# A change to a kernel

A Trainium2 kernel in raw Bass. Each change is traced through the code before it is run; then its result is given, and at the end why.

## The inputs

From the reference program:

~~~python
kernel_name = 'mk_macaron_d1_jaxref_r2_d80416'
_drawn_inputs = setup_inputs
def setup_inputs(seed: int=0):
    np.random.seed(seed)
    _w = jnp.asarray
    def _L0_attn_setup():
        import jax, jax.numpy as jnp
        import numpy as np
        BSZ, T, D, N, R = (2, 1024, 1024, 16, 128)
        key = jax.random.key(seed)
        ks = jax.random.split(key, 5)
        x = jax.random.normal(ks[0], (BSZ, T, D), dtype=jnp.float32)
        W_xproj = jax.random.normal(ks[1], (R + 2 * N, D), dtype=jnp.float32) * 0.02
        W_dt = jax.random.normal(ks[2], (D, R), dtype=jnp.float32) * 0.02
        b_dt = jnp.exp(jax.random.uniform(ks[3], (D,), minval=np.log(0.001), maxval=np.log(0.1)).astype(jnp.float32))
        A_log = jax.random.normal(ks[4], (D, N), dtype=jnp.float32) * 0.01
        D_param = jnp.ones((D,), dtype=jnp.float32)
        return {'x': x, 'W_xproj': W_xproj, 'W_dt': W_dt, 'b_dt': b_dt, 'A_log': A_log, 'D_param': D_param}
    _L0_attn_in = _L0_attn_setup()
    def _L0_ffn_setup():
        import jax, jax.numpy as jnp
        import numpy as np
        TOPK = 4
        key = jax.random.key(seed)
        k_x, k_a, k_b, k_w, k_bias = jax.random.split(key, 5)
        b, s, h, j, a, r = (4, 1024, 1024, 1024, 64, 16)
        x = jax.random.normal(k_x, (b, s, h), dtype=jnp.float32)
        A = jax.random.normal(k_a, (a, r, h), dtype=jnp.float32) * 0.02
        B = jax.random.normal(k_b, (a, j, r), dtype=jnp.float32) * 0.02
        W = jax.random.normal(k_w, (j, h), dtype=jnp.float32) * 0.02
        bias = jax.random.normal(k_bias, (j,), dtype=jnp.float32) * 0.02
        return {'x': x, 'A': A, 'B': B, 'W': W, 'bias': bias}
    _L0_ffn_in = _L0_ffn_setup()
    _d = {'L0_attn_x': _L0_attn_in['x'], 'L0_attn_W_xproj': _L0_attn_in['W_xproj'], 'L0_attn_W_dt': _L0_attn_in['W_dt'], 'L0_attn_b_dt': _L0_attn_in['b_dt'], 'L0_attn_A_log': _L0_attn_in['A_log'], 'L0_attn_D_param': _L0_attn_in['D_param'], 'L0_ffn_A': _L0_ffn_in['A'], 'L0_ffn_B': _L0_ffn_in['B'], 'L0_ffn_W': _L0_ffn_in['W'], 'L0_ffn_bias': _L0_ffn_in['bias']}
    _x0 = _d['L0_attn_x']
    _d['L0_attn_x'] = jax.random.normal(jax.random.fold_in(jax.random.key(seed), 1), (2, 2048, 1024), dtype=_x0.dtype)
    del _x0
    return _d
def setup_inputs(seed=0):
    import zlib
    import numpy as np
    out = dict(_drawn_inputs(seed))
    spreads = {'L0_attn_D_param': (1.0, 0.2)}
    factors = {'L0_attn_b_dt': 5.578, 'L0_attn_A_log': 8.0, 'L0_ffn_A': 3.11, 'L0_ffn_bias': 3.66}
    for name, (base, spread) in spreads.items():
        noise = np.random.default_rng([zlib.crc32(name.encode()), seed]).standard_normal(out[name].shape)
        drawn = base * np.exp(spread * noise) if base else spread * noise
        out[name] = jnp.asarray(drawn.astype(out[name].dtype))
    for name, factor in factors.items():
        out[name] = (out[name] * factor).astype(out[name].dtype)
    return out
~~~

## The kernel

This version passes the check below. Parts that the changes do not touch are left out, as marked.

~~~python
import concourse.bass as bass
from concourse import mybir
from contextlib import ExitStack
P = 128
NG = 32
TOPK = 4
EPS = 1e-5
X_SCALE = 1024.0
V_SCALE = 2.0 ** -21
NH = 4
NPR = 3
NXT = 3
# ... lines 13 to 18 left out
        self.u, self.kind, self.p, self.h = u, kind, u % 2, u // 2
# ... lines 20 to 23 left out
        self.after = None
        self.f1s, self.f2s, self.z_end = 0, 0, 0
def plan(NF, NCH, KD):
    NSL = NCH * NG + 3
    slot_unit, first = {}, 0
    for u in range(SCAN0, SCAN1):
        last = (u + 1 - SCAN0) * (NCH * NG) // (SCAN1 - SCAN0)
# ... lines 31 to 44 left out
    f1_at = [a.u for a in us if a.kind == 1]
    for n in range(NSL):
        us[slot_unit[n][0]].slots.append(n)
    NTL = NCH * KD
    prev = (0, 0)
    for t in range(NTL):
# ... lines 51 to 54 left out
        if t % KD == 0:
            f = f1_at[4 * (t // KD) + 3]
# ... lines 57 to 60 left out
    for a, b in zip(us, us[1:] + [None]):
        a.after = b
        f1s += a.kind == 1
        f2s += a.kind == 2
# ... lines 65 to 67 left out
def build(nc, x, AT, BT, WT, bias, WxT, WdtT, b_dt, A_log, D_par, out):
    f32, f16, bf16, i32 = mybir.dt.float32, mybir.dt.float16, mybir.dt.bfloat16, mybir.dt.int32
    ALU, ACT, AX = mybir.AluOpType, mybir.ActivationFunctionType, mybir.AxisListType
    RMAX = bass.bass_isa.ReduceOp.max
    BSZ, T, D = x.shape
    KD = D // P
    R16 = 16
    NE = AT.shape[1] // R16
    NS = 16
    NN = 4
    NJ = P // NN
# ... lines 79 to 81 left out
    NF = NTOK // P
    CT = 4 * P
    NCH = NTOK // CT
    CB = NCH // BSZ
    HF = D // 2
    KB = KD // 2
    NGRP = NCH * NG
    x_r = x.rearrange("b t d -> (b t) d")
    out_r = out.rearrange("b t d -> (b t) d")
    x2_d = nc.dram_tensor("x2_scratch", (NTOK, D), f32, kind="Internal").ap()
    xnT_d = nc.dram_tensor("xnT_scratch", (NTOK, D), f32, kind="Internal").ap()
# ... lines 93 to 98 stand in the diff
    dr_u = dr_d.rearrange("(u p) t -> p u t", p=P)
    US = plan(NF, NCH, KD)
    ctx = ExitStack()
    with ctx:
        def sb(name, shape, dt=f32):
            return ctx.enter_context(nc.sbuf_tensor(name, shape, dt))
        def sem(name):
            return ctx.enter_context(nc.semaphore(name))
        wA = sb("wA", [P, 2, KD, D], f16)
        wB = sb("wB", [P, 2, KD, D], f16)
        wW = sb("wW", [P, 2, KD, D], f16)
        wx = sb("wx", [P, KD, NX])
        wdt = sb("wdt", [RX, D])
        mreg = sb("mreg", [P, (4 * NH + 4 * NPR + 8 + NXT + 3) * CT])
        o = 0
        Hr = mreg[:, o:o + 4 * NH * CT].rearrange("p (g s t) -> p g s t", g=NH, s=4); o += 4 * NH * CT
        Dr = mreg[:, o:o + 2 * NPR * CT].rearrange("p (s t) -> p s t", s=2 * NPR); o += 2 * NPR * CT
        Ur = mreg[:, o:o + 2 * NPR * CT].rearrange("p (s t) -> p s t", s=2 * NPR); o += 2 * NPR * CT
        Br = mreg[:, o:o + 4 * CT].rearrange("p (s t) -> p s t", s=4); o += 4 * CT
        Cr = mreg[:, o:o + 4 * CT].rearrange("p (s t) -> p s t", s=4); o += 4 * CT
# ... lines 119 to 125 stand in the diff
        auxs3 = auxs[:, :].rearrange("p (k t) -> p k t", k=KD)
        xT = sb("xT", [P, 2, KD, P], f16)
        sel = sb("sel", [P, D])
        sel3 = sel[:, :].rearrange("p (a r) -> p a r", r=R16)
        un = sel[:, :].bitcast(f16).rearrange("p (c a r) -> p c a r", c=2, r=R16)
# ... lines 131 to 136 stand in the diff
        onesb = sb("onesb", [P, P], bf16)
        idf = sb("idf", [P, P])
        idh = sb("idh", [P, P], f16)
        Em = sb("Em", [P, NJ])
        nA = sb("nA", [P, P])
        hst = sb("hst", [P, P])
        bdt = sb("bdt", [P, KD])
        Dp = sb("Dp", [P, KD])
        n2 = sb("n2", [P, NE + 4])
        n2m = sb("n2m", [P, NE + 4])
# ... lines 147 to 153 stand in the diff
        lnb = {n: {k: sb(f"{n}_{k}", [P, w]) for k, w in
                   (("st", 12), ("mv", 2), ("ve", 1), ("r0", 1), ("t", 1), ("r", 1), ("nm", 1))} for n in ("ln1", "ln2")}
        def pb(name, shape, dt=f32):
            return ctx.enter_context(nc.psum_tensor(name, shape, dt))
        pv = pb("pv", [P, 2, HF])
        po = pb("po", [P, 2, HF])
        pt = pb("pt", [P, HF])
        pA = pb("pA", [P, 2, CT])
        py = pb("py", [P, CT])
        pth = (pt[:, :].bitcast(f16), pv[:, 0, :].bitcast(f16))
        ptn = (pv[:, 0, :], pt[:, :])
        pj = pv[:, 0, :]
# ... lines 166 to 174 stand in the diff
        s_stx = [sem(f"s_stx{n}") for n in range(2)]
        s_stn = sem("s_stn"); s_stp = sem("s_stp"); s_std = sem("s_std")
        s_mv = sem("s_mv"); s_xn = sem("s_xn")
        s_xT = sem("s_xT"); s_xhi = sem("s_xhi"); s_xlo = sem("s_xlo")
        s_vec = sem("s_vec"); s_sq = sem("s_sq"); s_n2 = sem("s_n2"); s_mk = sem("s_mk"); s_gm = sem("s_gm")
        s_u = sem("s_u"); s_uT = sem("s_uT"); s_uc = sem("s_uc")
        s_out = sem("s_out"); s_res = sem("s_res")
        s_mv2 = sem("s_mv2"); s_xn2 = sem("s_xn2")
        s_nT = sem("s_nT"); s_nc = sem("s_nc"); s_pj = sem("s_pj"); s_pc = sem("s_pc")
        s_yT = sem("s_yT"); s_ya = sem("s_ya")
        s_ldr = sem("s_ldr")
        s_ldb = [sem(f"s_ldb{n}") for n in range(4)]; s_ldc = [sem(f"s_ldc{n}") for n in range(4)]
        s_ldt = [sem(f"s_ldt{n}") for n in range(NXT)]; s_sty = [sem(f"s_sty{n}") for n in range(NXT)]
        s_ldd = [sem(f"s_ldd{n}") for n in range(NPR)]; s_ldu = [sem(f"s_ldu{n}") for n in range(NPR)]
        s_z = sem("s_z"); s_l = sem("s_l"); s_du = sem("s_du"); s_dc = sem("s_dc")
        s_dA = sem("s_dA"); s_sc = sem("s_sc"); s_sv = sem("s_sv"); s_bm = sem("s_bm"); s_cm = sem("s_cm")
        s_e = sem("s_e"); s_y = sem("s_y")
        block = ctx.enter_context(nc.Block())
        def column(i):
            return 16 * (i // 16 % KD) + i % 16
        def slot_of(a, n):
            return a.slots[n] if n < len(a.slots) else None
        def blocks_in(a):
            groups = [g for g in a.slots if g < NGRP]
# ... lines 199 to 219 stand in the diff
                if b.kind == 2:
                    row = b.v * P
                    sp.wait_ge(s_out, a.u * 2 + 2)
                    for n in range(NXT):
                        sp.wait_ge(s_sty[n], 16 * len(range(n, (b.v // 4 + 1) * KD, NXT)))
                    src = yT_d[row:row + P, :].rearrange("p (k t) -> p k t", t=P)
                    sp.dma_start(auxy, src).then_inc(s_ldy, 16)
            def load_x(b, a):
                sp.wait_ge(s_stx[b.p], b.h * 16)
                sp.wait_ge(s_xn2, a.f1s - (a.kind == 1))
                row = (b.w if b.kind == 1 else b.v) * P
                sp.dma_start(xin[:, b.p, :], (x_r if b.kind == 1 else x2_d)[row:row + P, :]).then_inc(s_ldx[b.p], 16)
            def pair_of(t, what, h):
                rows = dd_d[(2 * t + what) * P:(2 * t + what + 1) * P, :].rearrange("(j s) t -> j (s t)", s=4)
                return rows[:, 2 * h * CT:2 * (h + 1) * CT].unsqueeze(1).broadcast_to([NJ, NN, 2 * CT])
# ... lines 235 to 246 left out
            def spread_b(q, g):
                sp.wait_ge(s_stp, 32 * (4 * q + 4))
                sp.wait_ge(s_bm, 2 * max(NG * q - 4 + g + 1, 0) if q else 0)
                src = bc_d[NN * g:NN * (g + 1), q * CT:(q + 1) * CT].unsqueeze(0).broadcast_to([NJ, NN, CT])
                sp.dma_start(Br[:, g, :], src).then_inc(s_ldb[g], 16)
            def spread_c(q, g):
                sp.wait_ge(s_stp, 32 * (4 * q + 4))
                sp.wait_ge(s_cm, NG * q - 4 + g + 1 if q else 0)
                src = bc_d[NS + NN * g:NS + NN * (g + 1), q * CT:(q + 1) * CT].unsqueeze(0).broadcast_to([NJ, NN, CT])
                sp.dma_start(Cr[:, g, :], src).then_inc(s_ldc[g], 16)
            def load_ranks(q):
                sp.wait_ge(s_stp, 32 * (4 * q + 4))
                sp.wait_ge(s_z, KD * q)
                sp.dma_start(pieces(drT), dr_u[:, 4 * q:4 * q + 4, :]).then_inc(s_ldr, 16)
            def load_tile(t):
                q, k = t // KD, t % KD
# ... lines 263 to 267 left out
            def store_tile(t):
                q, k = t // KD, t % KD
                sp.wait_ge(s_y, t + 1)
                sp.dma_start(yT_u[:, 4 * q:4 * q + 4, k, :], pieces(xt[:, t % NXT, :])).then_inc(s_sty[t % NXT], 16)
            def slot(a, n):
                G = slot_of(a, n)
# ... lines 274 to 289 left out
            def unit(l, a, b):
                late = l if l and l.kind == 1 else None
# ... lines 292 to 296 left out
                if late:
                    sp.wait_ge(s_nc, late.w * 2 + 2)
                    sp.dma_start(xnT_d[late.w * P:(late.w + 1) * P, :], auxs[:, :]).then_inc(s_stn, 16)
# ... lines 300 to 317 left out
                dst = (x2_d if a.kind == 1 else out_r)[(a.w if a.kind == 1 else a.v) * P:, :][0:P, :]
                sp.dma_start(dst, xin[:, a.p, :]).then_inc(s_stx[a.p], 16)
# ... lines 320 to 323 left out
            for l, a in zip([None] + US, US):
# ... lines 325 to 328 left out
        def _(pool):
            pool.memset(idf[:, :], 0.0).then_inc(s_idz, 1)
            pool.memset(idh[:, :], 0.0).then_inc(s_idz, 1)
            pool.wait_ge(s_idz, 2)
            for m in (idf, idh):
# ... lines 334 to 342 stand in the diff
                pool.wait_ge(s_ldb[g], 16 * (G // NG + 1))
                b = Br[:, g, :].unsqueeze(1)
                pair = [(2 * t + h) % NPR for h in range(2)]
                if g in (1, 2) and pair[0] < pair[1]:
                    u = Ur[:, 2 * pair[0]:2 * pair[0] + 4, :]
                    pool.tensor_tensor(Hr[:, G % NH, :, :], u, b.broadcast_to([P, 4, CT]), ALU.mult).then_inc(s_bm, 2)
                    return
                for h in range(2):
                    pool.wait_ge(s_ldu[pair[h]], 16 * ((2 * t + h) // NPR + 1))
                    u = Ur[:, 2 * pair[h]:2 * pair[h] + 2, :]
                    pool.tensor_tensor(Hr[:, G % NH, 2 * h:2 * h + 2, :], u, b.broadcast_to([P, 2, CT]),
                                       ALU.mult).then_inc(s_bm, 1)
            def times_c(G):
                g = G % 4
                pool.wait_ge(s_sv, G + 1)
# ... lines 358 to 363 stand in the diff
                if G + 2 < NGRP:
                    times_b(G + 2)
                times_c(G)
        @block.tensor
        def _(pe):
            pe.wait_ge(s_id, 3)
            def blocks(dst, src, sem_done, idt):
                for k in range(KB):
                    last = nc.tensor.transpose(dst[:, k * P:(k + 1) * P], src(k), idt)
                last.then_inc(sem_done, 1)
            def product(dst, lhs, w, nb, third, first, stop):
                if third < 2:
                    for k in range(third * KB, (third + 1) * KB):
                        for wb in range(2):
                            last = nc.tensor.matmul(dst, lhs[:, 0, k, :], w[:, wb, k, nb * HF:(nb + 1) * HF],
                                                    start=(first and k == 0 and wb == 0), stop=False)
                else:
                    for k in range(KD):
                        last = nc.tensor.matmul(dst, lhs[:, 1, k, :], w[:, 0, k, nb * HF:(nb + 1) * HF],
                                                start=False, stop=(stop and k == KD - 1))
                return last
            def norm_blocks(b, half):
                if half == 0:
                    pe.wait_ge(s_xn, b.u + 1)
                pe.wait_ge(s_uc, max(b.u * 2 - half, 0))
                blocks(ptn[half], lambda k: xn[:, (half * KB + k) * P:(half * KB + k + 1) * P], s_xT, idf[:, :])
            def y_blocks(b, half):
                if half == 0:
                    pe.wait_ge(s_ldy, b.v * 16 + 16)
# ... lines 393 to 398 stand in the diff
                    pe.wait_ge(s_xlo, b.u * 2 + (1 if third == 0 else 2))
                last = product(pv[:, nb, :], xT, wA, nb, third, True, True)
# ... lines 401 to 406 stand in the diff
                product(po[:, nb, :], xT, wW, nb, third, False, False)
            def routed_blocks(a, part):
                pe.wait_ge(s_u, a.u * 2 + 1 + part)
                for k in range(KD):
# ... lines 411 to 416 stand in the diff
                if third == 2:
                    last.then_inc(s_out, 1)
            def scan_blocks(l, half):
                if half == 0:
                    pe.wait_ge(s_xn2, l.w + 1)
                else:
# ... lines 423 to 428 stand in the diff
                    for k in range(KD):
                        last = nc.tensor.matmul(pj[:, n * P:(n + 1) * P], wx[:, k, col:col + P], auxs3[:, k, :],
                                                start=(k == 0), stop=(k == KD - 1))
                last.then_inc(s_pj, 1)
            def z(a, pos):
# ... lines 434 to 436 left out
                q, k = t // KD, t % KD
# ... lines 438 to 442 left out
            def states(a, n):
                G = slot_of(a, n)
# ... lines 445 to 451 left out
                for s in range(4):
                    last = nc.tensor.matmul(py[32 * s:32 * s + 32, :], Em[:, :], Hr[:, G % NH, s, :],
                                            start=(g == 0), stop=(g == 3), tile_position=(0, 32 * s))
                last.then_inc(s_e, 1)
            def unit(l, a, b):
                late = l if l and l.kind == 1 else None
                y = b if b and b.kind == 2 else None
# ... lines 459 to 501 left out
                if b:
                    experts(b, 0, 0)
                if b:
                    experts(b, 0, 1)
                if b:
                    experts(b, 0, 2)
                if b:
                    pe.wait_ge(s_dc, a.z_end)
                    experts(b, 1, 0)
                if b:
                    experts(b, 1, 1)
# ... lines 513 to 540 stand in the diff
                nc.scalar.activation(t["ve"][:, :], t["mv"][:, 1:2], ACT.Identity, bias=cst[:, 0:1])
                nc.scalar.activation(t["nm"][:, :], t["mv"][:, 0:1], ACT.Identity, scale=-1.0)
                act.drain()
                nc.scalar.activation(t["r0"][:, :], t["r0"][:, :], ACT.Exp, scale=-0.5)
                act.drain()
                nc.scalar.activation(t["t"][:, :], t["ve"][:, :], ACT.Identity, scale=t["r0"][:, :])
                act.drain()
                nc.scalar.activation(t["t"][:, :], t["t"][:, :], ACT.Identity, scale=t["r0"][:, :])
                act.drain()
                scale = X_SCALE if scale_col == 1 else 1.0
                nc.scalar.activation(t["t"][:, :], t["t"][:, :], ACT.Identity, scale=-0.5 * scale,
                                     bias=cst[:, scale_col:scale_col + 1])
                act.drain()
                nc.scalar.activation(t["r"][:, :], t["t"][:, :], ACT.Identity, scale=t["r0"][:, :])
                act.drain()
                nc.scalar.activation(t["nm"][:, :], t["nm"][:, :], ACT.Identity, scale=t["r"][:, :])
                act.drain()
# ... lines 558 to 560 left out
            def normed(b, nT):
                act.wait_ge(s_nT, nT)
                nc.scalar.activation(xn[:, :], xin[:, b.p, :], ACT.Identity, scale=lnb["ln1"]["r"][:, :],
                                     bias=lnb["ln1"]["nm"][:, :]).then_inc(s_xn, 1)
            def high(b, half):
                act.wait_ge(s_xT, b.u * 2 + 1 + half)
                nc.scalar.activation(xT[:, 0, half * KB:(half + 1) * KB, :].rearrange("p k t -> p (k t)"), ptn[half],
                                     ACT.Copy).then_inc(s_xhi, 1)
            def squares(b, nb):
                act.wait_ge(s_vec, b.u * 2 + 1 + nb)
                if nb == 0:
                    act.wait_ge(s_uT, b.u * 2)
                nc.scalar.activation(sel[:, nb * HF:(nb + 1) * HF], pv[:, nb, :], ACT.Square).then_inc(s_sq, 1)
            def chosen(a):
                act.wait_ge(s_n2, a.u + 1)
                nc.scalar.activation(mask[:, :], n2m[:, 0:NE], ACT.Relu, scale=-1.0).then_inc(s_mk, 1)
            def routed_copy(a, part, y_done):
                act.wait_ge(s_uT, a.u * 2 + 1 + part)
                if part == 0:
                    act.wait_ge(s_yT, 2 * y_done)
                nc.scalar.activation(uT[:, part, :, :].rearrange("p k t -> p (k t)"), pth[part], ACT.Copy).then_inc(s_uc, 1)
            def normed2(a, xT_done):
# ... lines 583 to 585 left out
                nc.scalar.activation(xn[:, :], xin[:, a.p, :], ACT.Identity, scale=lnb["ln2"]["r"][:, :],
                                     bias=lnb["ln2"]["nm"][:, :]).then_inc(s_xn2, 1)
            def scan_input_copies(l, half):
# ... lines 589 to 591 left out
                nc.scalar.activation(auxs[:, half * HF:(half + 1) * HF], pt[:, :], ACT.Copy).then_inc(s_nc, 1)
            def projection_copies(l):
# ... lines 594 to 597 left out
                act.drain().then_inc(s_pc, 1)
            def magnitudes(a, pos):
# ... lines 600 to 602 left out
                k = t % KD
                act.wait_ge(s_z, t + 1)
                act.wait_ge(s_std, 32 * t)
                nc.scalar.activation(dd[:, 0, :], pz, ACT.Abs, bias=bdt[:, k:k + 1])
                nc.scalar.activation(dd[:, 1, :], pz, ACT.Relu, bias=bdt[:, k:k + 1])
            def softplus(a, pos):
# ... lines 609 to 611 left out
                act.drain()
                nc.scalar.activation(dd[:, 0, :], dd[:, 0, :], ACT.Exp, scale=-1.0)
                act.drain()
                nc.scalar.activation(pz, dd[:, 0, :], ACT.Ln, bias=1.0).then_inc(s_l, 1)
# ... lines 616 to 627 left out
            def decay(i):
# ... lines 629 to 634 left out
                nc.scalar.activation(pA[:, i % 2, :], Dr[:, 2 * (n % NPR) + i % 2, :], ACT.Exp, scale=nA[:, c:c + 1]).then_inc(s_dA, 1)
            def unit(l, a, b):
                late = l if l and l.kind == 1 else None
                first, count = blocks_in(a)
                def decays(lo, hi):
                    for i in range(lo, hi):
                        if count and i < count + 2:
                            decay(first + i)
                if a.u == SCAN0:
# ... lines 644 to 650 stand in the diff
                decays(2, 4)
                if late:
                    scan_input_copies(late, 1)
                decays(4, 5)
                magnitudes(a, 0)
# ... lines 656 to 662 left out
                routed_copy(a, 0, a.f2s + (b is not None and b.kind == 2))
# ... lines 664 to 669 left out
                if b:
                    normed(b, 2 * (a.f1s - (a.kind == 1)))
# ... lines 672 to 688 left out
                if a.kind == 1:
                    normed2(a, a.u * 2 + 4)
                decays(19, 20)
                if b:
                    squares(b, 0)
                decays(20, 22)
            act.wait_ge(s_eps, 1)
            prepare(US[0])
# ... lines 697 to 703 stand in the diff
        def _(dve):
            V = nc.vector
            V.memset(sc[:, :], 0.0)
            V.memset(brow[:, :], 0.0)
            V.memset(n2[:, NE:NE + 4], -1.0)
            V.memset(cst[:, 3:4], 0.0)
# ... lines 710 to 723 stand in the diff
                dve.drain()
                V.reciprocal(sc[:, 9:10], sc[:, 8:9])
# ... lines 726 to 779 stand in the diff
                    V.bn_stats(t["st"][:, 6 * n:6 * n + 6], src[:, n * HF:(n + 1) * HF])
                dve.drain()
                V.bn_aggr(t["mv"][:, :], t["st"][:, :]).then_inc(s_done, 1)
            def add_y(b, half):
                if half == 0:
                    dve.wait_ge(s_ldx[b.p], b.h * 16 + 16)
                dve.wait_ge(s_yT, b.v * 2 + 1 + half)
                dst = xin[:, b.p, half * HF:(half + 1) * HF]
                V.tensor_tensor(dst, pt[:, :], dst, ALU.add).then_inc(s_ya, 1)
            def unit_stats(b):
                if b.kind == 1:
                    dve.wait_ge(s_ldx[b.p], b.h * 16 + 16)
                else:
                    dve.drain()
                dve.wait_ge(s_xn, b.u)
                stats("ln1", xin[:, b.p, :], s_mv)
            def low_part(b, half):
                dve.wait_ge(s_xhi, b.u * 2 + 1 + half)
                hi = xT[:, 0, half * KB:(half + 1) * KB, :].rearrange("p k t -> p (k t)")
                lo = xT[:, 1, half * KB:(half + 1) * KB, :].rearrange("p k t -> p (k t)")
                V.tensor_tensor(lo, ptn[half], hi, ALU.subtract).then_inc(s_xlo, 1)
            def sums(a, nb):
                dve.wait_ge(s_sq, a.u * 2 + 1 + nb)
                V.tensor_reduce(n2[:, nb * NE // 2:(nb + 1) * NE // 2], sel3[:, nb * NE // 2:(nb + 1) * NE // 2, :],
                                AX.X, ALU.add)
            def choose(a):
                sums(a, 1)
                dve.drain()
                V.max(top[:, :], n2[:, 0:NE])
                dve.drain()
                V.memset(top[:, TOPK:8], -1.0)
                dve.drain()
                dve.wait_ge(s_mk, a.u)
                V.match_replace(out=n2m[:, :], in_to_replace=top[:, :], in_values=n2[:, :], imm_value=-1.0).then_inc(s_n2, 1)
            def gather(a):
                mask_b = mask[:, :].unsqueeze(2).broadcast_to([P, NE, R16])
                dve.wait_ge(s_mk, a.u + 1)
                V.tensor_tensor(sel3, pv[:, :, :].rearrange("p b (a r) -> p (b a) r", r=R16), mask_b,
                                ALU.mult).then_inc(s_gm, 1)
                dve.drain()
                V.tensor_reduce(pvs, sel[:, :].rearrange("p (a r) -> p r a", r=R16), AX.X, ALU.add)
                dve.drain()
                V.tensor_scalar(vh0[:, :], pvs, V_SCALE, None, ALU.mult)
                V.scalar_tensor_tensor(un[:, 0, :, :], mask_b, V_SCALE, pvs.unsqueeze(1).broadcast_to([P, NE, R16]),
                                       ALU.mult, ALU.mult).then_inc(s_u, 1)
                dve.drain()
                V.scalar_tensor_tensor(pvl, pvs, V_SCALE, vh0[:, :], ALU.mult, ALU.subtract)
                dve.drain()
                V.tensor_tensor(un[:, 1, :, :], mask_b, pvl.unsqueeze(1).broadcast_to([P, NE, R16]), ALU.mult).then_inc(s_u, 1)
            def result(a, nb):
                dve.wait_ge(s_out, a.u * 2 + 1 + nb)
                dst = xin[:, a.p, nb * HF:(nb + 1) * HF]
                V.scalar_tensor_tensor(dst, po[:, nb, :], sc[:, 3:4], dst, ALU.mult, ALU.add).then_inc(s_res, 1)
            def delta(a, pos):
# ... lines 834 to 837 left out
                V.tensor_tensor(pz, pz, dd[:, 1, :], ALU.add)
                dve.drain()
                dve.wait_ge(s_ldt[t % NXT], 16 * (t // NXT + 1))
                V.tensor_tensor(dd[:, 1, :], pz, xt[:, t % NXT, :], ALU.mult).then_inc(s_du, 1)
            def scan(i):
# ... lines 843 to 849 left out
                V.tensor_tensor_scan(h, pA[:, i % 2, :], h, before, ALU.mult, ALU.add).then_inc(s_sc, 1)
                if s == 3:
                    dve.drain()
                    V.tensor_reduce(hst[:, c - 3:c + 1], Hr[:, G % NH, :, CT - 1:CT], AX.X, ALU.add).then_inc(s_sv, 1)
            def sum_up(a, n):
# ... lines 855 to 859 left out
                V.scalar_tensor_tensor(xt[:, t % NXT, :], xt[:, t % NXT, :], Dp[:, t % KD:t % KD + 1], py[:, :],
                                       ALU.mult, ALU.add).then_inc(s_y, 1)
            def unit(l, a, b):
# ... lines 863 to 873 left out
                if b and b.kind == 2:
                    add_y(b, 0)
                scans(4, 6)
                if b and b.kind == 2:
# ... lines 878 to 893 left out
                delta(a, 2)
                if a.kind == 1:
                    dve.drain()
                    dve.wait_ge(s_xn2, a.w)
                    stats("ln2", xin[:, a.p, :], s_mv2)
# ... lines 899 to 908 stand in the diff
           L0_ffn_A, L0_ffn_B, L0_ffn_W, L0_ffn_bias):
    import numpy as np
    import concourse.bacc as bacc
    from concourse.bass_utils import run_bass_kernel_spmd
    c = np.ascontiguousarray
    x = np.asarray(L0_attn_x)
    D = x.shape[2]
    A, B, W = np.asarray(L0_ffn_A), np.asarray(L0_ffn_B), np.asarray(L0_ffn_W)
    blocks = D // P
    arrays = {
        "x": c(x),
# ... lines 920 to 926 stand in the diff
        "A_log": c(np.asarray(L0_attn_A_log).reshape(blocks, 4, 32, 4, 4).transpose(2, 4, 0, 3, 1).reshape(P, -1)),
        "D_par": c(np.asarray(L0_attn_D_param).reshape(blocks, P).T),
    }
    nc = bacc.Bacc("TRN2", target_bir_lowering=False, num_devices=1, dynamic_dma_scratch_size=1024)
    args = [nc.dram_tensor(n, a.shape, mybir.dt.from_np(a.dtype), kind="ExternalInput").ap() for n, a in arrays.items()]
    out = nc.dram_tensor("out", x.shape, mybir.dt.float32, kind="ExternalOutput").ap()
# ... lines 933 to 935 left out
~~~

## The check

Each version is built for the chip and then run in the instruction-level simulator with its race detector on. The run must end, and the outputs must be finite and agree with the reference within bounds. A version can fail by a data race, a semaphore race, a deadlock, NaN or inf, wrong values, a read of memory that it has not written, or a refusal by the build. The simulator fills memory that was never written with NaN and refuses most reads of bytes that still belong to an earlier tile.

## Change 1, to the kernel above

~~~diff
--- before.py
+++ after.py
@@ -93,6 +93,7 @@
     yT_d = nc.dram_tensor("yT_scratch", (NTOK, D), f32, kind="Internal").ap()
     dr_d = nc.dram_tensor("delta_rank_scratch", (NTOK, P), f32, kind="Internal").ap()
     bc_d = nc.dram_tensor("bc_scratch", (2 * NS, NTOK), f32, kind="Internal").ap()
+    bi_d = nc.dram_tensor("bias_scratch", (3, D), bf16, kind="Internal").ap()
     dd_d = nc.dram_tensor("delta_scratch", (NCH * D * 2, CT), f32, kind="Internal").ap()
     xnT_u = xnT_d.rearrange("(u p) (k t) -> p u k t", p=P, t=P)
     yT_u = yT_d.rearrange("(u p) (k t) -> p u k t", p=P, t=P)
@@ -119,7 +120,12 @@
         xt = mreg[:, o:o + NXT * CT].rearrange("p (s t) -> p s t", s=NXT); o += NXT * CT
         dd = mreg[:, o:o + 2 * CT].rearrange("p (s t) -> p s t", s=2); o += 2 * CT
         drT = mreg[:, o:o + CT]; o += CT
-        stage = [mreg[:, n * KD * D:(n + 1) * KD * D].rearrange("p (k n) -> p k n", k=KD) for n in range(2)]
+        NB5 = 5
+        pieces_of = mreg[:, 0:(2 * KD + NB5) * D].rearrange("p (c n) -> p c n", n=D)
+        stA = pieces_of[:, 0:KD, :]
+        stW = pieces_of[:, KD:2 * KD, :]
+        stB = pieces_of[:, 2 * KD:2 * KD + NB5, :]
+        stB2 = pieces_of[:, 0:KD - NB5, :]
         xin = sb("xin", [P, 2, D])
         xn = sb("xn", [P, D])
         auxs = sb("auxs", [P, D])
@@ -131,6 +137,9 @@
         un2 = sel[:, :].bitcast(f16).rearrange("p (c k q) -> p c k q", c=2, k=KD)
         uT = sb("uT", [P, 2, KD, P], f16)
         auxy = uT[:, :, :, :].rearrange("p c k t -> p (c k t)").bitcast(f32).rearrange("p (k t) -> p k t", k=KD)
+        bia = auxs[:, 0:KD]
+        bir = auxs[:, KD:2 * KD]
+        bi3 = auxs[:, 2 * KD:4 * KD].bitcast(bf16)[:, 0:3 * KD].rearrange("p (r k) -> p r k", r=3)
         drs = auxs[:, 0:P]
         bcs = auxs[:, P:2 * P]
         brow = sb("brow", [P, D], bf16)
@@ -147,7 +156,8 @@
         top = sb("top", [P, 8])
         mask = sb("mask", [P, NE])
         vh0 = sb("vh0", [P, R16], f16)
-        amx = sb("amx", [P, 4])
+        amx = sb("amx", [P, 12])
+        amm = sb("amm", [P, 4])
         amr = sb("amr", [P, 4])
         sc = sb("sc", [P, 16])
         cst = sb("cst", [P, 4])
@@ -166,9 +176,14 @@
         pvs = pv[:, 0, 0:R16]
         pvl = pv[:, 0, R16:2 * R16]
         pz = pv[:, 1, :]
-        s_wld = [sem(f"s_wld{n}") for n in range(3)]
+        s_ldA = [sem(f"s_ldA{n}") for n in range(KD // 2)]
+        s_ldW = [sem(f"s_ldW{n}") for n in range(KD // 2)]
+        s_ldB = [sem(f"s_ldB{n}") for n in range(4)]
+        s_hiA = sem("s_hiA"); s_hiB = sem("s_hiB"); s_hiW = sem("s_hiW"); s_scA = sem("s_scA"); s_scB = sem("s_scB")
+        s_loA = sem("s_loA"); s_loAp = sem("s_loAp"); s_loW = sem("s_loW"); s_loB = sem("s_loB"); s_loBp = sem("s_loBp")
+        s_bld = sem("s_bld"); s_bst = sem("s_bst"); s_bsc = sem("s_bsc")
         s_cst = sem("s_cst"); s_idz = sem("s_idz"); s_id = sem("s_id"); s_amx = sem("s_amx"); s_amr = sem("s_amr")
-        s_scl = sem("s_scl"); s_whi = sem("s_whi"); s_wlo = sem("s_wlo"); s_bp = sem("s_bp"); s_bmv = sem("s_bmv")
+        s_scl = sem("s_scl"); s_bp = sem("s_bp"); s_bmv = sem("s_bmv")
         s_nA = sem("s_nA"); s_set = sem("s_set"); s_eps = sem("s_eps")
         s_ldx = [sem(f"s_ldx{n}") for n in range(2)]
         s_ldy = sem("s_ldy")
@@ -199,21 +214,28 @@
             return (4 * groups[0], 4 * len(groups)) if groups else (0, 0)
         @block.sync
         def _(sp):
-            sp.dma_start(stage[0], AT.rearrange("(k p) n -> p k n", p=P)).then_inc(s_wld[0], 16)
-            sp.dma_start(stage[1], WT.rearrange("(k p) n -> p k n", p=P)).then_inc(s_wld[2], 16)
+            sp.dma_start(xin[:, 0, :], x_r[0:P, :]).then_inc(s_ldx[0], 16)
+            A_r, W_r, B_r = (w.rearrange("(k p) n -> p k n", p=P) for w in (AT, WT, BT))
+            for n in range(KD // 2):
+                sp.dma_start(stA[:, 2 * n:2 * n + 2, :], A_r[:, 2 * n:2 * n + 2, :]).then_inc(s_ldA[n], 16)
+            sp.dma_start(bia, bias).then_inc(s_bld, 16)
+            for n in range(KD // 2):
+                sp.dma_start(stW[:, 2 * n:2 * n + 2, :], W_r[:, 2 * n:2 * n + 2, :]).then_inc(s_ldW[n], 16)
+            for n in range(2):
+                sp.dma_start(stB[:, 2 * n:2 * n + 2, :], B_r[:, 2 * n:2 * n + 2, :]).then_inc(s_ldB[n], 16)
+            sp.dma_start(stB[:, 4:NB5, :], B_r[:, 4:NB5, :]).then_inc(s_ldB[2], 16)
+            sp.wait_ge(s_bp, 1)
+            sp.dma_start(bi_d.rearrange("r (p k) -> p r k", k=KD), bi3).then_inc(s_bst, 16)
+            sp.wait_ge(s_hiA, KD - NB5)
+            sp.wait_ge(s_loA, KD - NB5)
+            sp.dma_start(stB2, B_r[:, NB5:KD, :]).then_inc(s_ldB[3], 16)
             sp.dma_start(bdt[:, :], b_dt).then_inc(s_cst, 16)
             sp.dma_start(Dp[:, :], D_par).then_inc(s_cst, 16)
             sp.dma_start(nA[:, :], A_log).then_inc(s_cst, 16)
             sp.dma_start(wx[:, :, :], WxT.rearrange("(k p) n -> p k n", p=P)).then_inc(s_cst, 16)
             sp.dma_start(wdt[:, :], WdtT).then_inc(s_cst, 16)
-            sp.dma_start(uT[0:1, :, :, :].rearrange("p c k t -> p (c k t)").bitcast(f32), bias).then_inc(s_cst, 16)
-            sp.dma_start(xin[:, 0, :], x_r[0:P, :]).then_inc(s_ldx[0], 16)
-            sp.wait_ge(s_whi, 1)
-            sp.wait_ge(s_wlo, 1)
-            sp.dma_start(stage[0], BT.rearrange("(k p) n -> p k n", p=P)).then_inc(s_wld[1], 16)
-            sp.wait_ge(s_bp, 1)
-            for n in range(2):
-                sp.dma_start(brow[n + 1:n + 2, :], auxs[0:1, n * HF:(n + 1) * HF].bitcast(bf16)).then_inc(s_bmv, 16)
+            sp.wait_ge(s_bst, 16)
+            sp.dma_start(brow[0:3, :], bi_d).then_inc(s_bmv, 16)
             def pieces(a):
                 return a.rearrange("p (u t) -> p u t", t=P)
             def load_y(b, a):
@@ -334,9 +356,11 @@
                 pool.affine_select(out=m[:, :], in_=m[:, :], compare_op=ALU.not_equal, fill=1.0, base=0,
                                    pattern=[[-1, P]], channel_multiplier=1).then_inc(s_id, 1)
             pool.memset(onesb[:, :], 1.0).then_inc(s_id, 1)
-            for n in range(3):
-                pool.wait_ge(s_amx, n + 1)
-                pool.partition_all_reduce(amr[:, n:n + 1], amx[:, n:n + 1], P, RMAX).then_inc(s_amr, 1)
+            def largest(n):
+                pool.wait_ge(s_amx, (1, 3, 2)[n])
+                pool.partition_all_reduce(amr[:, n:n + 1], amm[:, n:n + 1], P, RMAX).then_inc(s_amr, 1)
+            def low(w, k, src):
+                return pool.tensor_tensor(w[:, 1, k, :], src, w[:, 0, k, :], ALU.subtract)
             def times_b(G):
                 t, g = G // 4, G % 4
                 pool.wait_ge(s_e, max(G - NH + 1, 0))
@@ -358,6 +382,15 @@
                 pool.wait_ge(s_ldc[g], 16 * (G // NG + 1))
                 h = Hr[:, G % NH, :, :]
                 pool.tensor_tensor(h, h, Cr[:, g, :].unsqueeze(1).broadcast_to([P, 4, CT]), ALU.mult).then_inc(s_cm, 1)
+            largest(0)
+            for k in range(KD - NB5, KD):
+                pool.wait_ge(s_scA, k + 1 - (KD - NB5))
+                low(wA, k, stA[:, k, :]).then_inc(s_loAp, 1)
+            largest(2)
+            largest(1)
+            for k in range(KB, KD):
+                pool.wait_ge(s_scB, k + 1 - KB)
+                low(wB, k, stB[:, k, :] if k < NB5 else stB2[:, k - NB5, :]).then_inc(s_loBp, 1)
             times_b(0)
             times_b(1)
             for G in range(NGRP):
@@ -393,6 +426,43 @@
                 else:
                     pe.wait_ge(s_ya, b.v * 2 + 1)
                 blocks(pt, lambda k: auxy[:, half * KB + k, :], s_yT, idf[:, :])
+            def first_experts(b):
+                for k in range(KD):
+                    pe.wait_ge(s_hiA, k + 1)
+                    if k == 0:
+                        pe.wait_ge(s_xhi, 2)
+                        pe.wait_ge(s_xlo, 1)
+                    for nb in range(2):
+                        nc.tensor.matmul(pv[:, nb, :], xT[:, 0, k, :], wA[:, 0, k, nb * HF:(nb + 1) * HF],
+                                         start=(k == 0), stop=False)
+                pe.wait_ge(s_xlo, 2)
+                for k in range(KD):
+                    for nb in range(2):
+                        nc.tensor.matmul(pv[:, nb, :], xT[:, 1, k, :], wA[:, 0, k, nb * HF:(nb + 1) * HF],
+                                         start=False, stop=False)
+                pe.wait_ge(s_loA, KD - NB5)
+                for nb in range(2):
+                    for k in range(KD):
+                        if k >= KD - NB5:
+                            pe.wait_ge(s_loAp, k + 1 - (KD - NB5))
+                        last = nc.tensor.matmul(pv[:, nb, :], xT[:, 0, k, :], wA[:, 1, k, nb * HF:(nb + 1) * HF],
+                                                start=False, stop=(k == KD - 1))
+                    last.then_inc(s_vec, 1)
+            def first_base(a):
+                pe.wait_ge(s_bsc, 1)
+                for nb in range(2):
+                    nc.tensor.matmul(po[:, nb, :], onesb[:, :], brow[:, nb * HF:(nb + 1) * HF], start=True, stop=False)
+                for k in range(KD):
+                    pe.wait_ge(s_hiW, k + 1)
+                    for part in range(2):
+                        for nb in range(2):
+                            nc.tensor.matmul(po[:, nb, :], xT[:, part, k, :], wW[:, 0, k, nb * HF:(nb + 1) * HF],
+                                             start=False, stop=False)
+                for k in range(KD):
+                    pe.wait_ge(s_loW, k + 1)
+                    for nb in range(2):
+                        nc.tensor.matmul(po[:, nb, :], xT[:, 0, k, :], wW[:, 1, k, nb * HF:(nb + 1) * HF],
+                                         start=False, stop=False)
             def experts(b, nb, third):
                 if nb == 0 and third != 1:
                     pe.wait_ge(s_xhi, b.u * 2 + 2)
@@ -401,6 +471,10 @@
                 if third == 2:
                     last.then_inc(s_vec, 1)
             def base(a, nb, third):
+                if a.u == 0:
+                    if nb == 0 and third == 0:
+                        first_base(a)
+                    return
                 if third == 0:
                     pe.wait_ge(s_res, max(a.u * 2 - 1 + nb, 0))
                     nc.tensor.matmul(po[:, nb, :], onesb[:, :], brow[:, nb * HF:(nb + 1) * HF], start=True, stop=False)
@@ -411,6 +485,12 @@
                     last = nc.tensor.transpose(pth[part][:, k * P:(k + 1) * P], un2[:, part, k, :], idh[:, :])
                 last.then_inc(s_uT, 1)
             def routed(a, nb, third):
+                if a.u == 0 and nb == 0 and third == 0:
+                    pe.wait_ge(s_hiB, KB)
+                    pe.wait_ge(s_loB, KB)
+                elif a.u == 0 and nb == 0 and third == 1:
+                    pe.wait_ge(s_hiB, KD)
+                    pe.wait_ge(s_loBp, KD - KB)
                 if nb == 0 and third != 1:
                     pe.wait_ge(s_uc, a.u * 2 + (1 if third == 0 else 2))
                 last = product(po[:, nb, :], uT, wB, nb, third, False, True)
@@ -423,6 +503,9 @@
                     pe.wait_ge(s_nc, l.w * 2 + 1)
                 blocks(pt, lambda k: xn[:, (half * KB + k) * P:(half * KB + k + 1) * P], s_nT, idf[:, :])
             def scan_products(a, l):
+                if l.w == 0:
+                    pe.wait_ge(s_cst, 16 * 5)
+                    pe.wait_ge(s_set, 1)
                 pe.wait_ge(s_nc, l.w * 2 + 2)
                 pe.wait_ge(s_u, a.u * 2 + 2)
                 for n, col in enumerate((0, NX - P)):
@@ -513,28 +596,18 @@
                 if b:
                     experts(b, 1, 2)
                 states(a, 4)
-            pe.wait_ge(s_cst, 16 * 6)
-            pe.wait_ge(s_wlo, 3)
-            pe.wait_ge(s_whi, 3)
-            pe.wait_ge(s_bmv, 32)
-            pe.wait_ge(s_set, 1)
             norm_blocks(US[0], 0)
             norm_blocks(US[0], 1)
-            for nb in range(2):
-                for third in range(3):
-                    experts(US[0], nb, third)
+            first_experts(US[0])
             for l, a in zip([None] + US, US):
                 unit(l, a, a.after)
         @block.scalar
         def _(act):
             act.preload_act_table_set("natural_log_exp_and_others")
-            for n, (w, st, col) in enumerate(((wA, 0, 0), (wB, 0, 1), (wW, 1, 2))):
-                act.wait_ge(s_scl, 1 if n == 0 else 2)
-                for k in range(KD):
-                    last = nc.scalar.activation(w[:, 0, k, :], stage[st][:, k, :], ACT.Identity, scale=sc[:, col:col + 1])
-                last.then_inc(s_whi, 1)
-            act.wait_ge(s_cst, 16 * 6)
-            nc.scalar.activation(nA[:, :], nA[:, :], ACT.Exp).then_inc(s_nA, 1)
+            def weight(w, k, src, col, s_hi, s_scaled=None):
+                nc.scalar.activation(w[:, 0, k, :], src, ACT.Identity, scale=sc[:, col:col + 1]).then_inc(s_hi, 1)
+                if s_scaled:
+                    nc.scalar.activation(src, src, ACT.Identity, scale=sc[:, col:col + 1]).then_inc(s_scaled, 1)
             def refine(ln, scale_col):
                 t = lnb[ln]
                 nc.scalar.activation(t["r0"][:, :], t["mv"][:, 1:2], ACT.Ln, bias=cst[:, 0:1])
@@ -644,7 +717,8 @@
                     act.wait_ge(s_set, 1)
                     decay(0)
                     decay(1)
-                squares(a, 1)
+                if a.u:
+                    squares(a, 1)
                 chosen(a)
                 if late:
                     scan_input_copies(late, 0)
@@ -697,7 +771,18 @@
             normed(US[0], 0)
             high(US[0], 0)
             high(US[0], 1)
+            act.wait_ge(s_scl, 1)
+            for k in range(KD):
+                weight(wA, k, stA[:, k, :], 0, s_hiA, s_scA if k >= KD - NB5 else None)
+            act.wait_ge(s_scl, 2)
+            for k in range(KD):
+                weight(wW, k, stW[:, k, :], 2, s_hiW)
             squares(US[0], 0)
+            squares(US[0], 1)
+            for k in range(KD):
+                weight(wB, k, stB[:, k, :] if k < NB5 else stB2[:, k - NB5, :], 1, s_hiB, s_scB if k >= KB else None)
+            act.wait_ge(s_cst, 16 * 5)
+            nc.scalar.activation(nA[:, :], nA[:, :], ACT.Exp).then_inc(s_nA, 1)
             for l, a in zip([None] + US, US):
                 unit(l, a, a.after)
         @block.vector
@@ -710,14 +795,16 @@
             V.memset(cst[:, 0:1], EPS)
             V.memset(cst[:, 1:2], 1.5 * X_SCALE)
             V.memset(cst[:, 2:3], 1.5).then_inc(s_eps, 1)
-            order = ((0, 0, 0), (1, 0, 1), (2, 1, 2))
             dve.drain()
-            def largest(n, st, ld):
-                dve.wait_ge(s_wld[ld], 16)
-                V.tensor_reduce(amx[:, n:n + 1], stage[st].rearrange("p k n -> p (k n)"), AX.X, ALU.max,
-                                apply_absolute_value=True).then_inc(s_amx, 1)
+            def largest(n, piece, src, ld):
+                dve.wait_ge(ld, 16)
+                V.tensor_reduce(amx[:, 4 * n + piece:4 * n + piece + 1], src.rearrange("p k n -> p (k n)"), AX.X, ALU.max,
+                                apply_absolute_value=True)
+            def largest_of(n):
+                dve.drain()
+                V.tensor_reduce(amm[:, n:n + 1], amx[:, 4 * n:4 * n + 4], AX.X, ALU.max).then_inc(s_amx, 1)
             def power(n):
-                dve.wait_ge(s_amr, n + 1)
+                dve.wait_ge(s_amr, (1, 3, 2)[n])
                 V.tensor_scalar(sc[:, 8:9].bitcast(i32), amr[:, n:n + 1].bitcast(i32), 0x7F800000, None, ALU.bitwise_and)
                 dve.drain()
                 V.tensor_scalar(sc[:, 8:9], sc[:, 8:9], 2.0 ** -40, 2.0 ** 40, ALU.max, ALU.min)
@@ -726,54 +813,9 @@
                 dve.drain()
                 V.tensor_scalar(sc[:, 4 + n:5 + n], sc[:, 9:10], 2.0 ** 13, None, ALU.mult)
                 dve.drain()
-            def low(w, st, col, n):
-                dve.wait_ge(s_whi, n + 1)
-                for k in range(KD):
-                    last = V.scalar_tensor_tensor(w[:, 1, k, :], stage[st][:, k, :], sc[:, col:col + 1], w[:, 0, k, :],
-                                                  ALU.mult, ALU.subtract)
-                last.then_inc(s_wlo, 1)
-            largest(*order[0])
-            power(0)
-            V.tensor_copy(sc[:, 0:1], sc[:, 4:5]).then_inc(s_scl, 1)
-            low(wA, 0, 0, 0)
-            largest(*order[1])
-            largest(*order[2])
-            power(1)
-            power(2)
-            V.tensor_tensor(sc[:, 10:11], sc[:, 4:5], sc[:, 5:6], ALU.mult)
-            dve.drain()
-            V.tensor_scalar(sc[:, 10:11], sc[:, 10:11], 2.0 ** -7, None, ALU.mult)
-            V.tensor_scalar(sc[:, 11:12], sc[:, 6:7], X_SCALE, None, ALU.mult)
-            dve.drain()
-            V.tensor_tensor(sc[:, 12:13], sc[:, 10:11], sc[:, 11:12], ALU.min)
-            V.reciprocal(sc[:, 13:14], sc[:, 4:5])
-            dve.drain()
-            V.tensor_scalar(sc[:, 1:2], sc[:, 12:13], sc[:, 13:14], 2.0 ** 7, ALU.mult, ALU.mult)
-            V.reciprocal(sc[:, 14:15], sc[:, 12:13])
-            V.tensor_scalar(sc[:, 2:3], sc[:, 12:13], 1.0 / X_SCALE, None, ALU.mult).then_inc(s_scl, 1)
-            dve.drain()
-            V.tensor_scalar(sc[:, 3:4], sc[:, 14:15], 0.5, None, ALU.mult)
-            dve.wait_ge(s_cst, 16 * 6)
-            brw = uT[0:1, :, :, :].rearrange("p c k t -> p (c k t)").bitcast(f32)
-            b2, b3 = (auxs[0:1, n * HF:(n + 1) * HF].bitcast(bf16) for n in range(2))
-            V.tensor_scalar(xn[0:1, :], brw, sc[0:1, 12:13], None, ALU.mult)
-            dve.drain()
-            V.tensor_copy(brow[0:1, :], xn[0:1, :])
-            dve.drain()
-            V.tensor_tensor(xn[0:1, :], xn[0:1, :], brow[0:1, :], ALU.subtract)
-            dve.drain()
-            V.tensor_copy(b2, xn[0:1, :])
-            dve.drain()
-            V.tensor_tensor(xn[0:1, :], xn[0:1, :], b2, ALU.subtract)
-            dve.drain()
-            V.tensor_copy(b3, xn[0:1, :]).then_inc(s_bp, 1)
-            low(wB, 0, 1, 1)
-            low(wW, 1, 2, 2)
-            dve.wait_ge(s_id, 2)
-            V.tensor_reduce(Em[:, :], idf[:, :].rearrange("p (j n) -> p j n", n=NN), AX.X, ALU.add)
-            dve.wait_ge(s_nA, 1)
-            V.tensor_scalar(nA[:, :], nA[:, :], -1.0, None, ALU.mult)
-            dve.drain().then_inc(s_set, 1)
+            def low(w, k, src, col, s_hi):
+                dve.wait_ge(s_hi, k + 1)
+                return V.scalar_tensor_tensor(w[:, 1, k, :], src, sc[:, col:col + 1], w[:, 0, k, :], ALU.mult, ALU.subtract)
             def stats(ln, src, s_done):
                 t = lnb[ln]
                 for n in range(2):
@@ -899,10 +941,65 @@
                 scans(17, 20)
                 if b:
                     sums(b, 0)
+            def combine():
+                V.tensor_tensor(sc[:, 10:11], sc[:, 4:5], sc[:, 5:6], ALU.mult)
+                dve.drain()
+                V.tensor_scalar(sc[:, 10:11], sc[:, 10:11], 2.0 ** -7, None, ALU.mult)
+                V.tensor_scalar(sc[:, 11:12], sc[:, 6:7], X_SCALE, None, ALU.mult)
+                dve.drain()
+                V.tensor_tensor(sc[:, 12:13], sc[:, 10:11], sc[:, 11:12], ALU.min)
+                V.reciprocal(sc[:, 13:14], sc[:, 4:5])
+                dve.drain()
+                V.tensor_scalar(sc[:, 1:2], sc[:, 12:13], sc[:, 13:14], 2.0 ** 7, ALU.mult, ALU.mult)
+                V.reciprocal(sc[:, 14:15], sc[:, 12:13])
+                V.tensor_scalar(sc[:, 2:3], sc[:, 12:13], 1.0 / X_SCALE, None, ALU.mult).then_inc(s_scl, 1)
+                dve.drain()
+                V.tensor_scalar(sc[:, 3:4], sc[:, 14:15], 0.5, None, ALU.mult)
+            def split_bias():
+                dve.wait_ge(s_bld, 16)
+                V.tensor_copy(bi3[:, 0, :], bia)
+                dve.drain()
+                V.tensor_tensor(bir, bia, bi3[:, 0, :], ALU.subtract)
+                dve.drain()
+                V.tensor_copy(bi3[:, 1, :], bir)
+                dve.drain()
+                V.tensor_tensor(bir, bir, bi3[:, 1, :], ALU.subtract)
+                dve.drain()
+                V.tensor_copy(bi3[:, 2, :], bir).then_inc(s_bp, 1)
             unit_stats(US[0])
+            for n in range(KD // 2):
+                largest(0, n, stA[:, 2 * n:2 * n + 2, :], s_ldA[n])
+            largest_of(0)
+            split_bias()
+            power(0)
+            V.tensor_copy(sc[:, 0:1], sc[:, 4:5]).then_inc(s_scl, 1)
             low_part(US[0], 0)
             low_part(US[0], 1)
+            for k in range(KD - NB5):
+                low(wA, k, stA[:, k, :], 0, s_hiA).then_inc(s_loA, 1)
+            for n in range(KD // 2):
+                largest(2, n, stW[:, 2 * n:2 * n + 2, :], s_ldW[n])
+            largest_of(2)
+            for n in range(2):
+                largest(1, n, stB[:, 2 * n:2 * n + 2, :], s_ldB[n])
+            largest(1, 2, stB[:, 4:NB5, :], s_ldB[2])
+            largest(1, 3, stB2, s_ldB[3])
+            largest_of(1)
+            power(2)
+            power(1)
+            combine()
+            dve.wait_ge(s_bmv, 16)
+            V.tensor_scalar(brow[0:3, :], brow[0:3, :], sc[0:3, 12:13], None, ALU.mult).then_inc(s_bsc, 1)
+            for k in range(KD):
+                low(wW, k, stW[:, k, :], 2, s_hiW).then_inc(s_loW, 1)
             sums(US[0], 0)
+            for k in range(KB):
+                low(wB, k, stB[:, k, :], 1, s_hiB).then_inc(s_loB, 1)
+            dve.wait_ge(s_id, 2)
+            V.tensor_reduce(Em[:, :], idf[:, :].rearrange("p (j n) -> p j n", n=NN), AX.X, ALU.add)
+            dve.wait_ge(s_nA, 1)
+            V.tensor_scalar(nA[:, :], nA[:, :], -1.0, None, ALU.mult)
+            dve.drain().then_inc(s_set, 1)
             for l, a in zip([None] + US, US):
                 unit(l, a, a.after)
 def kernel(L0_attn_x, L0_attn_W_xproj, L0_attn_W_dt, L0_attn_b_dt, L0_attn_A_log, L0_attn_D_param,
@@ -920,7 +1017,7 @@
         "AT": c(A.reshape(-1, D).T),
         "BT": c(B.transpose(0, 2, 1).reshape(-1, B.shape[1])),
         "WT": c(W.T),
-        "bias": c(np.asarray(L0_ffn_bias).reshape(1, -1)),
+        "bias": c(np.asarray(L0_ffn_bias).reshape(P, -1)),
         "WxT": c(np.asarray(L0_attn_W_xproj).T),
         "WdtT": c(np.asarray(L0_attn_W_dt).T),
         "b_dt": c(np.asarray(L0_attn_b_dt).reshape(blocks, P).T),
~~~

### Trace

1. Hunks in order.
- DRAM `bi_d` (3, D) bf16 is added.
- `mreg` is re-cut into `stA`, `stW`, `stB`, `stB2`.
- Views `bia`, `bir`, `bi3` are made in `auxs`.
- `amx` widens and `amm` is new.
- `s_wld`, `s_whi`, `s_wlo` give way to per-piece semaphores.
- The sync prologue is reordered.
- Pool gets `largest` and `low` for wA k 3..7 and wB k 4..7.
- PE gets `first_experts`, `first_base`, routed waits and a scan wait, and loses five prologue waits.
- ACT scales weights per k, after `high`, and `squares(US[0], 1)` moves up.
- DVE gets piecewise maxima, `split_bias`, `combine` and lows.
- The host bias becomes (128, 8).

2. Shapes. `mreg` holds (16+12+8+3+3)·512 = 21504 floats. `pieces_of` takes (16+5)·1024 = 21504, an exact fit. `stA` is pieces 0..7, `stW` 8..15, `stB` 16..20, `stB2` 0..2. `bi3` takes auxs columns 16..31, which is 32 bf16, of which 24 are used.

3. SBUF total in bytes, with NX = 160 from R + 2N. Weights 98304, wx 5120, wdt 4096, mreg 86016, xin 8192, five 4 KiB buffers 20480, brow 2048: 224256. onesb through hst add 2176; bdt, Dp, n2, n2m 608; top through cst 480; lnb 152: 227672. The limit is roughly 229376 less the 1024 scratch, so about 228,200. Were every small tensor padded to 32 bytes, about 456 more gives 228128. It fits both ways, though narrowly. Semaphores come to about 100 against the 256 on the core, of which some are reserved.

4. Does the `stB2` load overwrite live data? It lands on stA k 0..2. Readers are the DVE maxima, ACT hi for k 0..2 and DVE low for k 0..2. Sync waits `s_hiA` 3 and `s_loA` 3. The maxima precede the lows on DVE. Pool reads only k 3..7. Nothing live remains there.

5. Maxima indexing. DVE raises `s_amx` in the order n = 0, 2, 1. Pool runs `largest(0)`, `(2)`, `(1)` with waits 1, 2, 3 from `(1, 3, 2)[n]`. `power(0)`, `(2)`, `(1)` wait `s_amr` 1, 2, 3. Each n fills four `amx` columns: n=1 uses 4..7 from pieces of size 2, 2, 1, 3, totalling 8. No column is read unwritten, and `largest_of` drains first.

6. In-place scaling. For k = 3 ACT writes wA hi from stA[3] (`s_hiA` 4), then scales stA[3] (`s_scA` 1). Pool waits k+1-3 = 1. For k = 7 the wait is 5. The Trainium skill (VectorE/PSUM pages) calls the ScalarE queue strict FIFO, and each ACT write reads the same elements at the same positions. Pool then computes scaled f32 minus f16 in SBUF, a legal operand set, with a power-of-two scale, so the value equals the DVE form. For wB, k 4 uses stB[4] and k 5..7 use stB2[0..2]; `s_scB` waits run 1..4. The DVE lows for wB take k 0..3, unscaled, with the scale operand. No k is scaled twice.

7. Could the prologue deadlock?
- DVE: unit_stats needs x. Then stA maxima, bias, and `power(0)` needing Pool's first reduce, which needs only `s_amx` 1. `s_scl` becomes 1.
- DVE low_part needs `s_xhi`: ACT `normed` from `s_mv`, PE transposes, ACT `high`, none behind a weight wait.
- wA lows need hiA 1..3, available after `s_scl` 1.
- B maxima need `s_ldB[3]`, whose sync waits (`s_bp`, hiA, loA) are all raised before.
- Pool's five wA lows need scA 5, also behind only `s_scl` 1; then reduces 2 and 1.
- `combine` raises `s_scl` 2 and ACT proceeds to wW.
- ACT `squares` waits `s_vec` 1 and 2: PE needs hiA 8, xlo 2, loA 3, loAp 5, all met.
- DVE `s_bmv`: sync issues it after the `s_bst` store, independent of DVE's later work.
- wW lows need hiW, `sums` needs `s_sq` 1, wB lows need hiB 1..4, and `s_nA` needs `s_cst` 80, five loads.
The chain ends with no cycle.

8. PSUM. `ptn[0]` is pv bank 0 and `ptn[1]` is pt. `first_experts` begins pv with start=True only after xhi 2 and xlo 1, so both readers of pv[0] are finished. low_part(1) reads pt, another bank. `start=(k == 0)` is once per bank, and each bank is its own zero region. `last.then_inc(s_vec, 1)` sits in the nb loop, giving 1 then 2. While ACT squares pv[0], PE writes pv[1], so they do not share a bank.

9. `first_base` waits `s_bsc` 1, then hiW and loW per k up to 8. xT low was covered by xlo 2 earlier on PE. Products are hi·hi, lo·hi and hi·lo, matching `product`. Later base calls for u 0 return. Reads of xT move earlier, so `high(b)` is no less protected. The exact place of base in the PE unit is left out, but its waits need only prologue work.

10. Routed at u 0: third 0 uses k 0..3 with hiB 4 and loB 4; third 1 uses k 4..7 with hiB 8 and loBp 4; third 2 needs hi only. The call order is in left-out lines. With third 1 following third 0, all operands are covered.

11. Bias. bias[p·8+k] sits at partition p. The split goes to `bi3`, with `s_bp` on its last write after drains. The store view "r (p k) -> p r k" returns element p·8+k of row r. The reload waits `s_bst` 16, as the DMA page demands for a dependent DMA. Is the `brow` memset ordered before the reload? It precedes `s_bp` on DVE, which sync waited. Scaling bf16 by a power of two is exact, after `s_bmv` 16 and the `combine` drain. Rows 3.. stay zero. `auxs` is next written by ACT after PE work that followed `s_bsc`, itself later than the store.

12. Removed PE waits. wx, wdt and Em are covered at `scan_products` l.w 0 by `s_cst` 80 and `s_set`. bdt is covered by ACT's own `s_cst` wait, and Dp through `s_nA`. brow is covered by `s_bsc`.

13. Reuse of `mreg` by the scan. Piece 20 overlaps dd[1] and drT. Its last reader is Pool, at wB k 4. ACT writes dd after `s_z`, a PE step behind routed's `s_loBp` 4. drT loads wait `s_stp`, which follows the projections. Hr is written by Pool after its own lows, behind its wait on `s_ldb`, whose load waits `s_stp`, which follows the projections and so routed's `s_loBp` 4. stW and stB readers on DVE precede `s_set`. So the new staging is dead before reuse.

14. Weighing: no fault stands. The riskiest access is the `stB2` load over stA, closed by `sp.wait_ge(s_loA, KD - NB5)` with the hiA wait. Remaining doubt lies in narrow SBUF room and the left-out unit order. The forecast is a pass.

Verdict before the run: it passes the check (chance of passing: 85 in 100).

### Result

The version passed the check.

## Why change 1 passed

A near version failed with a data race:

~~~text
PsumBankConflict: PSUM bank conflict (core 0): PE WRITE(pv) and the earlier DVE READ(pv) both use PSUM bank 0, partitions 0-31, and nothing orders them: the earlier instruction is DVE instruction #26 and engine PE is only synchronized with DVE instructions through #25.
Prior Instruction I-25939 : DVE TensorTensor wait:S[s_xhi]>=1 out=[dt.float16@xT_set+1024:[[2048, 128], [1, 512]]] in=[dt.float32@pv_set:[[1024, 128], [1, 512]], dt.float16@xT_set:[[2048, 128], [1, 512]]] op=AluOpType.subtract  update:S[s_xlo]++1
[cut]
~~~

From that version to this one:

~~~diff
--- before.py
+++ after.py
@@ -432,4 +432,5 @@
                     if k == 0:
                         pe.wait_ge(s_xhi, 2)
+                        pe.wait_ge(s_xlo, 1)
                     for nb in range(2):
                         nc.tensor.matmul(pv[:, nb, :], xT[:, 0, k, :], wA[:, 0, k, nb * HF:(nb + 1) * HF],
~~~

The place that the near version shows breaking is the first write of `first_experts` into `pv`. `ptn[0]` is `pv[:, 0, :]`: ACT `high(US[0], 0)` and DVE `low_part(US[0], 0)` both read the transposed block there, and `first_experts` then starts its sums in the same bank.

`pe.wait_ge(s_xhi, 2)` covers only ACT's reads. `pe.wait_ge(s_xlo, 1)` makes PE wait until DVE has finished its subtraction. `low_part(US[0], 1)` reads `pt`, so 1 is enough before the first product. `pe.wait_ge(s_xlo, 2)` comes later, before `xT[:, 1, k, :]` is read.

The near version differs in that one line. Its message names exactly this pair: PE WRITE(pv) against DVE instruction #26, the TensorTensor that waits `s_xhi` >= 1, writes `xT` at +1024 and raises `s_xlo`. PE was synchronized only through #25. In the kernel before the change, `experts` at third 0 held `pe.wait_ge(s_xlo, b.u * 2 + (1 if third == 0 else 2))`, which is 1 for unit 0.

The deciding rule comes from the message and from the PSUM page: accesses by two engines to one bank and quadrant need an order. By that page an overlap on the chip raises `PSUM_COLLISION` and can give wrong read data; not run.

The trace in hindsight. The forecast was right. Step 8 decided it: it names `ptn[0]` as pv bank 0, requires "xhi 2 and xlo 1" before `start=True`, and places `low_part(US[0], 1)` in `pt`. Step 6 cites the VectorE page for the ScalarE queue being strict FIFO; the PSUM page says so. Recounting gives 21504 floats in `mreg`, 227672 bytes of SBUF, 228128 with 32-byte padding, and 99 semaphores. Step 3's doubt about narrow space is settled, since the build accepted it. Steps 9, 10 and 13 leaned on the left-out order inside the PE `unit`; the pass settles that for the simulator only.

To carry over. When a specialised first-trip copy of a matmul routine replaces a general one, list every engine that still reads the PSUM bank it starts writing and find a wait for each. A wait on ACT's reader does not cover DVE's, unless ACT had itself waited for DVE's before that read.
